# One transformer layer with causal grouped-query attention and routed top-two experts

A Trainium2 kernel in raw Bass, and a series of changes to it. Each change is traced through the code, then its result is given.

`plan()` writes one global list of steps, `order`, and every engine walks that list and executes its own share of each step. The engines are ordered only by semaphores: compute instructions add 1, each DMA adds 16, and `slot` turns a running index into a semaphore name and a threshold. Queries and keys are split into three bf16 parts, stored to DRAM in `parts`, and loaded into one of three SBUF buffers in `stack`, where six part products of 16 features fill 96 partitions; head group 0 is loaded by `first_stack`, group 1 by a `stack` step planned before the loop over head groups, and the others by `stack` steps planned two groups ahead. For each head group a `max` pass finds the row maxima, `maxT` negates them, splits them in two and loads them into rows 96 and 97 of the buffer, and then `score`, the exponential and `pv` follow. The attention output is normalised, projected and routed, and the expert blocks are added into the output by indirect DMA.

## The inputs

The reference program's inputs, by name, type and shape:

~~~text
L0_attn_x: float32 [4, 1024, 256]
L0_attn_W_theta: float32 [64, 256]
L0_attn_W_phi: float32 [64, 256]
L0_attn_W_g: float32 [256, 256]
L0_ffn_ln1_w: float32 [256]
L0_ffn_ln2_w: float32 [256]
L0_ffn_wqkv: float32 [384, 256]
L0_ffn_wo: float32 [256, 256]
L0_ffn_gate_w: float32 [8, 256]
L0_ffn_w13: float32 [8, 1024, 256]
L0_ffn_w2: float32 [8, 256, 512]
~~~

## The kernel

This version passes the check below. Parts that the changes do not touch are left out, as marked.

~~~python
from contextlib import ExitStack
import numpy as np
import concourse.bass as bass
from concourse import mybir
F32 = mybir.dt.float32
BF16 = mybir.dt.bfloat16
I32 = mybir.dt.int32
U32 = mybir.dt.uint32
ALU = mybir.AluOpType
ACT = mybir.ActivationFunctionType
AX = mybir.AxisListType
P = 128
NBATCH, SEQ, D = 4, 1024, 256
KD = D // P
TPB = SEQ // P
NTILE = NBATCH * TPB
LATENT = 64
NH, NKV, HD = 16, 4, 16
GRP = NH // NKV
QK = (NH + NKV) * HD
QKV = (NH + 2 * NKV) * HD
NE, TOPK, FFN = 8, 2, 512
KF = FFN // P
EPS = 1e-5
CH = 512
QR = SEQ // CH
TPR = CH // P
THETA = 10000.0
HK = NKV * HD // 2
KPARTS = (3, 2, 1)
STACK = sum(KPARTS) * HD
NMAX = 2
MASKED = -1e38
NSTACK = 3
GROUPS = ((0, 1, 2), (3,))
RW = D + 2
NOWHERE = 1 << 20
PAD_BLOCKS = 4
NROW = max(len(g) for g in GROUPS) * TPB
NBLK, NYOUT = 7, 4
def n_blocks(batches):
    return (TOPK * len(batches) * SEQ + NE * (P - 1)) // P
NB = [n_blocks(g) for g in GROUPS]
WORK = [(gi, c) for gi in range(len(GROUPS)) for c in range(NB[gi])]
HEAD_GROUPS = [(b, g) for b in range(NBATCH) for g in range(NKV)]
def max_units(r):
    units = []
    for jj in range(TPR):
        j = r * TPR + jj
        if r:
            units += [(j, 0, CH, [hh], False, 0) for hh in range(GRP)]
        w = (jj + 1) * P
        nh = {1: 4, 2: 2}.get(jj + 1, 1)
        units += [(j, r * CH, w, list(range(h0, h0 + nh)), True, 1 if r else 0) for h0 in range(0, GRP, nh)]
    return units
RSQRT_STEPS = 12
def route_steps(gi):
    nt = len(GROUPS[gi]) * TPB
    return 1 + 4 * nt + 5, 3 + NE + 14 + NE
def plan():
    order = []
    count = {}
    def put(step):
        order.append(step)
        count[step[0]] = count.get(step[0], 0) + 1
    def pause(n):
        for _ in range(n):
            yield None
    def advance(gen):
        step = next(gen, False)
        if step:
            put(step)
        return step is not False
    def drain(gen):
        while advance(gen):
            pass
# ... lines 77 to 120 left out
    def max_pass(b, g, r):
        for u in range(len(max_units(r))):
            yield ("max", b, g, r, u)
        yield from pause(3)
        yield ("maxT", b, g, r)
    held, norms = [], []
    def attend(b, g, r):
        nk = (r + 1) * TPR
        for kt in range(nk):
            for hh in range(GRP):
                yield ("score", b, g, r, kt, hh)
            if kt >= r * TPR:
                put(("mask", b, g, r, kt))
            held.append(("pv", b, g, r, kt))
            if len(held) > 1:
                yield held_pv()
        yield None
    def held_pv():
        step = held.pop(0)
        _, b, g, r, kt = step
        if kt == (r + 1) * TPR - 1:
            norms.append(normalise(b, g, r))
        return step
    def normalise(b, g, r):
        n = (b * NKV + g) * QR + r
        yield ("sums", b, g, r)
        yield from pause(11)
        yield ("recip", b, g, r)
        while count.get("norm", 0) < n:
            yield None
        yield ("spread", b, g, r)
        yield from pause(23)
        yield ("norm", b, g, r)
    def advance_norms():
        for q in list(norms):
            if not advance(q):
                norms.remove(q)
# ... lines 158 to 173 left out
    def closing(b):
        while count.get("norm", 0) < (b + 1) * NKV * QR:
            yield None
        yield from pause(8)
        yield from close(b)
    def route(gi):
        before, after = route_steps(gi)
        for i in range(before):
            yield ("route", gi, i)
        yield ("rank", gi)
        for i in range(before, before + after):
            yield ("route", gi, i)
        for s in range(TOPK):
            yield ("weight", gi, s)
            for c in range(len(GROUPS[gi]) * TPB):
                yield ("scatter", gi, s, c)
                yield from pause((6, 1)[gi])
    def weights():
        for k in range(KD):
            for x in range(NE):
                yield ("w13", k, x)
        while count.get("base", 0) < (NBATCH - 1) * TPB:
            yield None
        for x in range(EARLY):
            yield ("w2", x)
    def fill_rows():
        for gi in range(len(GROUPS)):
            for i in range(-(-NB[gi] // PAD_BLOCKS)):
                yield ("fill", gi, i)
    def sides(b):
        if b:
            yield from closing(b - 1)
        if b + 1 < NBATCH:
            yield from project(b + 1)
        else:
            yield from route(0)
            for x in range(EARLY, NE):
                yield ("w2", x)
    put(("pair",))
    drain(project(0))
    put(("stack", 0, 1))
    drain(max_pass(0, 0, 0))
    late, filling = max_pass(0, 0, 1), fill_rows()
    for _ in range(10):
        advance(late)
    background = weights()
    def first_group():
        yield from attend(0, 0, 0)
        while advance(late):
            pass
        yield from attend(0, 0, 1)
    def both(b, g):
        for r in range(QR):
            yield from attend(b, g, r)
    def both_max(b, g):
        for r in range(QR):
            yield from max_pass(b, g, r)
    for n, (b, g) in enumerate(HEAD_GROUPS):
        if g == 0:
            side, side_rate = sides(b), {0: 1.0, NBATCH - 1: 3.0}.get(b, 1.8)
        work = both(b, g) if n else first_group()
        ahead = both_max(*HEAD_GROUPS[n + 1]) if n + 1 < len(HEAD_GROUPS) else iter(())
        ahead_due = side_due = 0.0
        for k, step in enumerate(work):
            if step:
                put(step)
            if n == 0 and (advance(late) or advance(late)):
                continue
            if b == NBATCH - 1 and k % 8 == 0:
                advance(background)
            if k % 20 == 0:
                advance(filling)
            ahead_due += 0.83
            side_due += side_rate
            while ahead_due >= 1:
                advance(ahead)
                ahead_due -= 1
            while side_due >= 1:
                advance(side)
                side_due -= 1
            advance_norms()
            if k == 45 and n + 2 < len(HEAD_GROUPS):
                if g == 2 and b + 1 < NBATCH:
                    drain(side)
                put(("stack", *HEAD_GROUPS[n + 2]))
        drain(ahead)
    while held:
        put(held_pv())
    drain(side)
    drain(background)
    put(("experts",))
    def last_side():
        yield from closing(NBATCH - 1)
        yield from route(1)
    def experts():
        n = len(WORK)
        for w in range(4):
            put(("fetch", w))
        put(("blockT", 0))
        for w in range(n + 1):
            if w < n:
                put(("up", w, 0))
                yield w
            if w >= 1:
                put(("gatedT", w - 1))
            if w + 1 < n:
                put(("blockT", w + 1))
            if w < n:
                yield w
                put(("up", w, 1))
                yield w
            if w >= 1:
                put(("down", w - 1))
            if w + 4 < n:
                put(("fetch", w + 4))
            yield w
    side, side_due = last_side(), 0.0
    for w in experts():
        advance_norms()
# ... lines 293 to 299 left out
EARLY = (KD * D * 2 + KD * QKV + TPB * D + TPB * NKV * 32 + 2 * CH) // (KF * D)
class Queue:
    def __init__(self, engine, sem):
        self.engine, self.sem, self.passed = engine, sem, {}
    def wait_ge(self, name, n):
        if n > self.passed.get(name, 0):
            self.passed[name] = n
            self.engine.wait_ge(self.sem[name], n)
def slot(name, depth, m, parts=1):
    return f"{name}{m % depth}", 16 * parts * (m // depth + 1)
def mega_kernel(nc, x, wtheta, wphi, wgT, ln1, ln2, wqkvT, woT, gateT, w13T, w2T,
                rope_q, rope_k, eye, tri, ids, out):
    with ExitStack() as ctx:
# ... lines 313 to 317 left out
        def sb(name, shape, dt=F32):
            return ctx.enter_context(nc.sbuf_tensor(name, shape, dt))[:]
        def carve(mem, sizes):
            at, views = 0, []
            for n in sizes:
                views.append(mem[:, at:at + n])
                at += n
            assert at <= mem.shape[1], (at, mem.shape)
            return views
        def grid(view, a):
            return view.rearrange("p (a b) -> p a b", a=a)
# ... lines 329 to 397 left out
        def hot(gi):
            return routing[gi][6].bitcast(BF16)[:, 0:len(GROUPS[gi]) * TPB * NE]
        def places(gi):
            nt = len(GROUPS[gi]) * TPB
            wk, wts = routing[gi][8], routing[gi][7]
            return (wk[:, 0:nt], wk[:, nt:2 * nt]), (wts[:, 0:nt], wts[:, nt:2 * nt])
        bank = [ctx.enter_context(nc.psum_tensor(f"bank{i}", [P, CH], F32))[:] for i in range(8)]
# ... lines 405 to 414 left out
        for step in order:
            if step[0] == "experts":
                banks, taken = [6, 7], 0
            if step[0] not in emptied or step[0] == "gram" and step[2]:
                continue
            i = banks[taken % len(banks)]
            taken += 1
            turn[step] = bank[i], free.get(i)
            free[i] = emptied[step[0]](step)
        recips = nc.dram_tensor("recips", [NBATCH * NKV * QR, GRP, CH], F32, kind="Internal").ap()
        parts = [nc.dram_tensor(f"qk_parts{b}", [3, QK, SEQ], BF16, kind="Internal").ap() for b in range(NBATCH)]
        rows = [nc.dram_tensor(f"routed{i}", [n * P, RW], F32, kind="Internal").ap() for i, n in enumerate(NB)]
# ... lines 427 to 429 left out
        def kview(w):
            return w.rearrange("(k p) n -> p k n", p=P)
        def q_rows(b, qp):
            return parts[b][qp, 0:NH * HD, :].rearrange("(i g h) t -> g i h t", g=NKV, h=GRP)
        names = ["load_eye", "load_latent", "load_wg", "load_wqkv", "load_rope", "load_tri", "load_ids", "load_ln2", "load_wo", "load_gate",
                 "x_half0", "x_half1", "set", "ids2", "first_stack0", "first_stack1", "stack0", "stack1", "stack2",
                 "pair_mm", "xnT_mm", "gram_mm", "square_mm", "x1_mm", "hT_mm", "v_mm", "k_mm", "q1_mm", "q2_mm", "max_mm", "maxT_mm",
                 "score_mm", "pv_mm", "wo_mm", "h2T_mm", "gate_mm", "rank_mm", "blockT_mm", "up_mm", "gatedT_mm", "down_mm",
                 "pair_out", "xnT_out", "gram_out", "square_out", "hT_out", "v_out", "split_hi", "split_mid", "exp", "pv_out", "h2T_out",
                 "weight_exp", "silu", "gatedT_out",
                 "const", "wqkv", "stats", "aggr", "norm1", "xn", "x1", "stats2", "aggr2", "norm2", "h", "rope", "split_sum", "split_res", "split_lo",
                 "max", "mxc", "neg", "recip", "norm", "x2", "stats3", "aggr3", "norm3", "h2", "logits", "route", "rank_out", "weight",
                 "blockT_out", "gated", "y", "mask", "base", "add_out"]
        for name, depth in (("split_store", 4), ("max_load", 2), ("sums_load", 2), ("recips_store", 2), ("spread", 2), ("pack", 2),
                            ("base_store", 4), ("w13_load", 4), ("w2_load", 4), ("block_load", 6), ("pad_store", 2), ("scatter", 6)):
            names += [f"{name}{i}" for i in range(depth)]
        sem = {n: ctx.enter_context(nc.semaphore(n)) for n in names}
        def buffer_loaded(q, b, g, r):
            n = b * NKV + g
            if n == 0:
                for c in range(r + 1):
                    q.wait_ge(f"first_stack{c}", 16 * (len(KPARTS) + sum(KPARTS)))
            else:
                q.wait_ge(f"stack{n % NSTACK}", 16 * 2 * len(KPARTS) * (n // NSTACK + (n % NSTACK > 0)))
        def landed(q, name, depth, n):
            for m in range(max(n - depth, 0), n):
                q.wait_ge(*slot(name, depth, m))
        def split_unit(b, c, u):
            return (b * QR + c) * 3 + u
        def chunk(b, g, r):
            return (b * NKV + g) * QR + r
        def scatters(gi):
            return sum(TOPK * len(g) * TPB for g in GROUPS[:gi + 1])
        def routed(gi, part):
            n = sum(sum(route_steps(i)) for i in range(gi))
            first, second = route_steps(gi)
            return n + {"hot": first, "places": first + 3 + NE + 14, "all": first + second}[part]
        block = ctx.enter_context(nc.Block())
        @block.sync
        def _(e):
            q = Queue(e, sem)
            def load_x(b):
                for i in range(2):
                    half = slice(i * TPB // 2, (i + 1) * TPB // 2)
                    q.wait_ge(f"x_half{i}", 16 * b)
                    if b > 1:
                        landed(q, "base_store", 4, (b - 1) * TPB)
                    e.dma_start(x1[b % 2][:, half], x_v[b][:, half]).then_inc(sem[f"x_half{i}"], 16)
# ... lines 478 to 483 left out
            e.dma_start(ln1_s, ln1.rearrange("(k p) -> p k", p=P), allow_slow_non_contiguous=True).then_inc(sem["load_wqkv"], 16)
            for dst, src in ((cosT, rope_q[0]), (sinT, rope_q[1]), (cosK[0:NKV * HD, :], rope_k[0]), (sinK[0:NKV * HD, :], rope_k[1])):
                e.dma_start(dst, src).then_inc(sem["load_rope"], 16)
            e.dma_start(tri_in.rearrange("p (a b) -> p a b", a=2), tri).then_inc(sem["load_tri"], 16)
# ... lines 488 to 491 left out
            def projected():
                q.wait_ge("square_mm", last["square"])
                q.wait_ge("v_mm", last["v"])
                q.wait_ge("q2_mm", last["q2_mm"])
                q.wait_ge("split_lo", last["k_mm"] * 3)
                q.wait_ge("rope", 7 * last["k_mm"])
                landed(q, "split_store", 4, last["k_mm"] * 3)
            for step in order:
                stage, *at = step
                if stage == "load_x" and at[0]:
                    load_x(at[0])
                elif stage == "split" and at[3] == 4:
                    b, c, u, _ = at
                    m, cols = split_unit(b, c, u), slice(c * CH, (c + 1) * CH)
                    r0, n = ((NH * HD, 2 * HK), (0, P), (P, P))[u]
                    q.wait_ge(*slot("split_store", 4, m - 4))
                    q.wait_ge("split_mid", m + 1)
                    q.wait_ge("split_lo", m + 1)
                    e.dma_start(parts[b][:, r0:r0 + n, cols].rearrange("s r t -> r s t"), splits[m % 2][0:n]).then_inc(sem[f"split_store{m % 4}"], 16)
                elif stage == "first_stack":
                    c, = at
                    cols, to = slice(c * CH, (c + 1) * CH), 0
                    landed(q, "split_store", 4, 3 * (c + 1))
                    for qp, nk in enumerate(KPARTS):
                        e.dma_start(stack[0][to:to + nk * HD, GRP, cols], parts[0][0:nk, NH * HD:QK:NKV, cols]).then_inc(sem[f"first_stack{c}"], 16)
                        for _ in range(nk):
                            e.dma_start(stack[0][to:to + HD, 0:GRP, cols], q_rows(0, qp)[0][:, :, cols]).then_inc(sem[f"first_stack{c}"], 16)
                            to += HD
                elif stage == "stack":
                    b, g = at
                    n, to = b * NKV + g, 0
                    s = stack[n % NSTACK]
                    landed(q, "split_store", 4, 3 * QR * (b + 1))
                    if n >= NSTACK:
                        done = n - NSTACK
                        q.wait_ge("score_mm", nth["score", done // NKV, done % NKV, QR - 1, SEQ // P - 1, GRP - 1])
                        q.wait_ge("max_mm", nth["max", done // NKV, done % NKV, QR - 1, len(max_units(QR - 1)) - 1])
                    for qp, nk in enumerate(KPARTS):
                        rows_to = slice(to, to + nk * HD)
                        to += nk * HD
                        e.dma_start(s[rows_to, 0:GRP, :].rearrange("p h t -> p (h t)"),
                                    q_rows(b, qp)[g].rearrange("i h t -> i (h t)").unsqueeze(0).broadcast_to([nk, HD, GRP * SEQ])
                                    ).then_inc(sem[f"stack{n % NSTACK}"], 16)
                        e.dma_start(s[rows_to, GRP, :], parts[b][0:nk, NH * HD + g:QK:NKV, :]).then_inc(sem[f"stack{n % NSTACK}"], 16)
                elif stage == "maxT":
                    b, g, r = at
                    m, s = chunk(b, g, r), stack[(b * NKV + g) % NSTACK]
                    q.wait_ge(*slot("max_load", 2, m - 2, 8))
                    q.wait_ge("neg", 3 * nth[step])
                    for c in range(NMAX):
                        for hh in range(GRP):
                            e.dma_start(s[STACK + c:STACK + c + 1, hh, r * CH:(r + 1) * CH], mneg_parts[hh * TPR:(hh + 1) * TPR, c, :]
                                        ).then_inc(sem[f"max_load{m % 2}"], 16)
                elif stage == "sums":
                    m = chunk(*at)
                    q.wait_ge("pv_out", m + 1)
                    q.wait_ge(*slot("recips_store", 2, m - 2))
                    e.dma_start(sums[m % 2], heads_out[m % 2][HD:P:32, :]).then_inc(sem[f"sums_load{m % 2}"], 16)
                elif stage == "recip":
                    m = chunk(*at)
                    q.wait_ge("recip", m + 1)
                    e.dma_start(recips[m].rearrange("h (p c) -> (h p) c", c=sums[0].shape[1]), sums[m % 2]).then_inc(sem[f"recips_store{m % 2}"], 16)
                elif stage == "spread":
                    m = chunk(*at)
                    q.wait_ge(*slot("recips_store", 2, m))
                    q.wait_ge("const", 4)
                    q.wait_ge("norm", m)
                    e.dma_start(recip_rows, recips[m].unsqueeze(1).broadcast_to([GRP, 32, CH])).then_inc(sem[f"spread{m % 2}"], 16)
                elif stage == "norm":
                    b, g, r = at
                    m = chunk(b, g, r)
                    k, row = divmod(g * GRP * HD, P)
                    q.wait_ge("norm", m + 1)
                    q.wait_ge(*slot("pack", 2, m - 2, GRP))
                    q.wait_ge("wo_mm", TPB * b)
                    for hh in range(GRP):
                        e.dma_start(attnT[row + hh * HD:row + (hh + 1) * HD, k, r * CH:(r + 1) * CH], heads_out[m % 2][32 * hh:32 * hh + HD, :]
                                    ).then_inc(sem[f"pack{m % 2}"], 16)
                elif stage == "base":
                    b, j = at
                    m = b * TPB + j
                    q.wait_ge(*slot("base_store", 4, m - 4))
                    q.wait_ge("base", m + 1)
                    e.dma_start(out_t[m], x1[b % 2][:, j]).then_inc(sem[f"base_store{m % 4}"], 16)
                elif stage == "fill":
                    gi, i = at
                    m = nth[step] - 1
                    to = rows[gi].rearrange("(n p) c -> p n c", p=P)[:, i * PAD_BLOCKS:min((i + 1) * PAD_BLOCKS, NB[gi])]
                    q.wait_ge(*slot("pad_store", 2, m - 2))
                    q.wait_ge("set", 2)
                    e.dma_start(to, pad.unsqueeze(1).broadcast_to([P, to.shape[1], RW])).then_inc(sem[f"pad_store{m % 2}"], 16)
                elif stage == "w13":
                    k, ex = at
                    m = nth[step] - 1
                    projected()
                    q.wait_ge(*slot("w13_load", 4, m - 4))
                    e.dma_start(w13_s[:, k, ex * 2 * FFN:(ex + 1) * 2 * FFN], w13T[k * P:(k + 1) * P, ex, :]).then_inc(sem[f"w13_load{m % 4}"], 16)
                elif stage == "w2":
                    ex, = at
                    m = nth[step] - 1
                    projected()
                    q.wait_ge(*slot("w2_load", 4, m - 4))
                    landed(q, "base_store", 4, (NBATCH - 1) * TPB)
                    q.wait_ge("pv_mm", nth["pv", NBATCH - 2, NKV - 1, QR - 1, SEQ // P - 1])
                    if ex >= EARLY:
                        q.wait_ge("route", routed(0, "all"))
# ... lines 598 to 603 left out
                elif stage == "fetch":
# ... lines 605 to 607 left out
                    if w >= 6:
                        q.wait_ge(*slot("block_load", 6, w - 6))
                    if w >= NBLK:
                        q.wait_ge("blockT_mm", w - NBLK + 1)
                        q.wait_ge("y", w - NBLK + 1)
                        q.wait_ge("add_out", 16 * (w - NBLK + 1))
                    e.dma_start(blocks[w % NBLK], rows[gi][c * P:(c + 1) * P, :]).then_inc(sem[f"block_load{w % 6}"], 16)
            q.wait_ge("add_out", 16 * len(WORK))
            landed(q, "base_store", 4, NTILE)
        @block.gpsimd
        def _(e):
            q = Queue(e, sem)
            made = 0
            def setting():
                nonlocal made
                q.wait_ge("set", made)
                made += 1
# ... lines 625 to 631 left out
            for v in v1:
                setting()
                e.memset(v[:, :, :, HD:HD + 1], 1.0).then_inc(sem["set"], 1)
            for s in stack:
                setting()
                e.memset(s[STACK:STACK + NMAX, GRP, :], 1.0).then_inc(sem["set"], 1)
            setting()
            q.wait_ge("load_ids", 16)
# ... lines 640 to 646 left out
            for step in order:
# ... lines 648 to 678 left out
                elif stage == "scatter":
                    gi, s, c = at
                    m = nth[step] - 1
                    t = GROUPS[gi][0] * TPB + c
                    q.wait_ge(*slot("scatter", 6, m - 6))
                    q.wait_ge("weight", nth["weight", gi, s])
                    landed(q, "pad_store", 2, sum(-(-n // PAD_BLOCKS) for n in NB[:gi + 1]))
# ... lines 686 to 688 left out
                elif stage == "down":
# ... lines 690 to 694 left out
                    e.indirect_dma_start(out_rows, bass.IndirectOffsetOnAxis(ap=blocks[w % NBLK].bitcast(I32)[:, D:D + 1], axis=0), youts[w % NYOUT], None,
                                         bounds_check=NBATCH * SEQ - 1, oob_is_err=False, compute_op=ALU.add).then_inc(sem["add_out"], 16)
            q.wait_ge("add_out", 16 * len(WORK))
        @block.scalar
        def _(e):
            q = Queue(e, sem)
            for step in order:
# ... lines 702 to 720 left out
                elif stage == "v":
# ... lines 722 to 724 left out
                    if b > 1:
                        q.wait_ge("pv_mm", nth["pv", b - 2, NKV - 1, QR - 1, SEQ // P - 1])
                    e.activation(v1[b % 2][:, :, :, 0:HD], turn[step][0].rearrange("p (t g c) -> p t g c", t=TPB, g=NKV), ACT.Copy
                                 ).then_inc(sem["v_out"], 1)
                elif stage == "split" and at[3] in (1, 3):
                    b, c, u, i = at
                    m, n = split_unit(b, c, u), (2 * HK, P, P)[u]
                    if i == 1:
                        q.wait_ge("split_sum", m + 1)
                        q.wait_ge(*slot("split_store", 4, m - 2))
                        e.activation(splits[m % 2][0:n, 0], qk32[0:n], ACT.Copy).then_inc(sem["split_hi"], 1)
                    else:
                        q.wait_ge("split_res", m + 1)
                        e.activation(splits[m % 2][0:n, 1], qres[0:n], ACT.Copy).then_inc(sem["split_mid"], 1)
                elif stage == "score":
# ... lines 740 to 742 left out
                    q.wait_ge("pv_mm", m - 1)
                    e.activation(probs[m % 2][:, hh, q0:CH], turn[step][0][:, q0:CH], ACT.Exp, scale=float(HD) ** -0.5).then_inc(sem["exp"], 1)
                elif stage == "pv":
                    b, g, r, kt = at
                    if kt == (r + 1) * TPR - 1:
                        m = chunk(b, g, r)
                        q.wait_ge("pv_mm", nth[step])
                        q.wait_ge(*slot("pack", 2, m - 2, GRP))
                        e.activation(heads_out[m % 2], pv_bank, ACT.Copy).then_inc(sem["pv_out"], 1)
                elif stage == "h2T":
# ... lines 753 to 771 left out
        def _(e):
            q = Queue(e, sem)
            made = {}
            def in_chain(name):
                q.wait_ge(name, made.get(name, 0))
                made[name] = made.get(name, 0) + 1
# ... lines 778 to 798 left out
            def norm1(b):
                q.wait_ge("aggr", TPB * (b + 1))
                yield from rsqrt("norm1", rt[:, 0], mv[:, :, 1], rt[:, 1], rt[:, 2], rt[:, 3])
# ... lines 802 to 818 left out
            def norm3(b):
                q.wait_ge("aggr3", TPB * (b + 1))
                in_chain("norm3")
                e.tensor_tensor(rt[:, 4], mv[:, :, 0], mv[:, :, 0], ALU.mult).then_inc(sem["norm3"], 1)
                yield
                in_chain("norm3")
                e.tensor_tensor(rt[:, 4], rt[:, 4], mv[:, :, 1], ALU.add).then_inc(sem["norm3"], 1)
                yield
                yield from rsqrt("norm3", rstd2, rt[:, 4], rt[:, 1], rt[:, 2], rt[:, 3])
            def route(gi):
# ... lines 829 to 840 left out
                else:
                    q.wait_ge("rope", 7 * NBATCH * QR)
                    landed(q, "pad_store", 2, last["fill"])
                in_chain(n)
# ... lines 845 to 861 left out
                in_chain(n)
                e.tensor_tensor(e1v, iota_e, q1.unsqueeze(2).broadcast_to([P, nt, NE]), ALU.is_equal).then_inc(sem[n], 1)
                yield
                in_chain(n)
                e.tensor_tensor(e2v, iota_e, q2.unsqueeze(2).broadcast_to([P, nt, NE]), ALU.is_equal).then_inc(sem[n], 1)
                yield
                in_chain(n)
# ... lines 869 to 915 left out
                in_chain(n)
                e.scalar_tensor_tensor(posv, startb.unsqueeze(1).broadcast_to([P, nt, NE]), float(P), posv, ALU.mult, ALU.add).then_inc(sem[n], 1)
                yield
                in_chain(n)
# ... lines 920 to 948 left out
            def go_on(make, *key):
                if (make, key) not in chains:
                    chains[make, key] = make(*key)
                next(chains[make, key])
            for step in order:
# ... lines 954 to 981 left out
                elif stage == "x1":
# ... lines 983 to 985 left out
                    q.wait_ge("xn", TPB * (b + 1))
                    e.tensor_tensor(to, grid(turn[step][0], 2), to, ALU.add).then_inc(sem["x1"], 1)
                elif stage == "stats2":
                    b, j = at
# ... lines 990 to 1006 left out
                elif stage == "k_mm":
# ... lines 1008 to 1012 left out
                    q.wait_ge("split_sum", n)
                    e.tensor_tensor(rot1[0:2 * HK], bk[0:2 * HK, :], cosK[0:2 * HK, cols], ALU.mult).then_inc(sem["rope"], 1)
                    e.tensor_tensor(rot2[lo], bk[hi, :], sinK[lo, cols], ALU.mult).then_inc(sem["rope"], 1)
                    e.tensor_tensor(rot2[hi], bk[lo, :], sinK[hi, cols], ALU.mult).then_inc(sem["rope"], 1)
                elif stage == "q2_mm":
                    b, c = at
# ... lines 1019 to 1022 left out
                    q.wait_ge("split_sum", n - 1)
                    e.tensor_tensor(rot3, first, cosT[:, cols], ALU.mult).then_inc(sem["rope"], 1)
                    e.tensor_tensor(rot4, second, sinT[:, cols], ALU.mult).then_inc(sem["rope"], 1)
                    q.wait_ge("split_sum", n + 1)
                    e.tensor_tensor(rot1, second, cosT[:, cols], ALU.mult).then_inc(sem["rope"], 1)
                    e.tensor_tensor(rot2, first, sinT[:, cols], ALU.mult).then_inc(sem["rope"], 1)
                elif stage == "split" and at[0] == 0 and at[3] in (0, 4):
                    b, c, u, i = at
                    m, n = split_unit(b, c, u), (2 * HK, P, P)[u]
                    r1, r2 = rots[u == 1]
                    sp3 = splits[m % 2]
                    if i == 0:
                        q.wait_ge("rope", 7 * (b * QR + c) + (3, 5, 7)[u])
                        q.wait_ge("split_res", m)
                        e.tensor_tensor(qk32[0:n], r1[0:n], r2[0:n], (ALU.add, ALU.subtract, ALU.add)[u]).then_inc(sem["split_sum"], 1)
                    else:
                        q.wait_ge("split_mid", m + 1)
                        e.tensor_tensor(sp3[0:n, 2], qres[0:n], sp3[0:n, 1], ALU.subtract).then_inc(sem["split_lo"], 1)
                elif stage == "max":
                    b, g, r, u = at
                    j, k0, w, hs, diag, half = max_units(r)[u]
                    to = mx[:, half, :].rearrange("p (h j) -> p h j", h=GRP)[:, hs[0]:hs[-1] + 1, j % TPR]
                    q.wait_ge("max_mm", nth[step])
                    m = chunk(b, g, r)
                    q.wait_ge("maxT_mm", m if r else m - 1)
                    q.wait_ge("mxc", m // QR)
                    e.tensor_reduce(to, turn[step][0][:, 0:len(hs) * w].rearrange("p (h k) -> p h k", h=len(hs)), AX.X, ALU.max).then_inc(sem["max"], 1)
                elif stage == "maxT":
                    b, g, r = at
                    m, bk = chunk(b, g, r), turn[step][0]
                    if r:
                        q.wait_ge("max", nth["max", b, g, r, len(max_units(r)) - 1])
                        q.wait_ge("maxT_mm", m)
                        e.tensor_tensor(mxc, mx[:, 0], mx[:, 1], ALU.max).then_inc(sem["mxc"], 1)
                    q.wait_ge("maxT_mm", m + 1)
                    e.tensor_scalar(mneg, bk[0:16, 0:P], -1.0, None, ALU.mult).then_inc(sem["neg"], 1)
                    q.wait_ge("neg", 3 * m + 1)
                    if m:
                        q.wait_ge(*slot("max_load", 2, m - 1, 8))
                    e.tensor_copy(mneg_parts[:, 0], mneg).then_inc(sem["neg"], 1)
                    q.wait_ge("neg", 3 * m + 2)
                    e.tensor_tensor(mneg_parts[:, 1], mneg, mneg_parts[:, 0], ALU.subtract).then_inc(sem["neg"], 1)
                elif stage == "recip":
                    m = chunk(*at)
                    q.wait_ge(*slot("sums_load", 2, m))
                    e.reciprocal(sums[m % 2], sums[m % 2]).then_inc(sem["recip"], 1)
                elif stage == "norm":
                    m = chunk(*at)
                    q.wait_ge(*slot("spread", 2, m))
                    e.tensor_tensor(heads_out[m % 2], heads_out[m % 2], recip_rows, ALU.mult).then_inc(sem["norm"], 1)
                elif stage == "wo":
                    b, j = at
                    o, t = b % 2, b * TPB + j
                    hr = hrow[:, t % NROW, 0:D]
                    q.wait_ge("norm2", (2 * RSQRT_STEPS + 4) * (b + 1))
                    q.wait_ge("x2", 2 * t)
                    e.tensor_scalar(yrow, x1[o][:, j], mean1[:, o, j:j + 1], rstd[:, o, j:j + 1], ALU.subtract, ALU.mult).then_inc(sem["x2"], 1)
# ... lines 1080 to 1086 left out
                    q.wait_ge("x2", 2 * t + 2)
                    q.wait_ge("aggr2", TPB * min(b + 2, NBATCH))
                    e.bn_stats(st[:, j], hr).then_inc(sem["stats3"], 1)
                elif stage == "aggr3":
# ... lines 1091 to 1140 left out
        def _(e):
            q = Queue(e, sem)
            offset = {}
            for step in order:
# ... lines 1145 to 1199 left out
                elif stage == "v":
# ... lines 1201 to 1203 left out
                    for j in range(TPB):
                        for k in range(KD):
                            m = e.matmul(bk[:, j * NKV * HD:(j + 1) * NKV * HD], hT[:, k, j * P:(j + 1) * P], wqkv_s[:, k, QK:QKV],
                                         start=(k == 0), stop=(k == KD - 1))
                    m.then_inc(sem["v_mm"], 1)
                elif stage in ("k_mm", "q1_mm", "q2_mm"):
                    b, c = at
                    r0, n = {"k_mm": (NH * HD, 2 * HK), "q1_mm": (0, P), "q2_mm": (P, P)}[stage]
                    q.wait_ge("hT_out", TPB // 2 * (b + 1))
                    q.wait_ge("wqkv", KD)
# ... lines 1214 to 1216 left out
                elif stage == "max":
                    b, g, r, u = at
                    j, k0, w, hs, diag, _ = max_units(r)[u]
                    s = stack[(b * NKV + g) % NSTACK]
                    buffer_loaded(q, b, g, r)
                    q.wait_ge("const", 4)
                    for c, hh in enumerate(hs):
                        m = e.matmul(bk[:, c * w:(c + 1) * w], s[0:STACK, hh, j * P:(j + 1) * P], s[0:STACK, GRP, k0:k0 + w], start=True, stop=not diag)
                        if diag:
                            m = e.matmul(bk[:, (c + 1) * w - P:(c + 1) * w], identb, causal, start=False, stop=True)
                    m.then_inc(sem["max_mm"], 1)
                elif stage == "maxT":
                    b, g, r = at
                    if r:
                        q.wait_ge("mxc", b * NKV + g + 1)
                    else:
                        q.wait_ge("max", nth["max", b, g, r, len(max_units(r)) - 1])
                    e.transpose(bk[0:16, 0:P], mxc if r else mx[:, 0], ident).then_inc(sem["maxT_mm"], 1)
                elif stage == "score":
                    b, g, r, kt, hh = at
                    q0, s = max(kt * P - r * CH, 0), stack[(b * NKV + g) % NSTACK]
                    q.wait_ge(*slot("max_load", 2, chunk(b, g, r), 8))
                    q.wait_ge("set", 9)
                    e.matmul(bk[:, q0:CH], s[0:STACK + NMAX, GRP, kt * P:(kt + 1) * P], s[0:STACK + NMAX, hh, r * CH + q0:(r + 1) * CH],
                             start=True, stop=True).then_inc(sem["score_mm"], 1)
                elif stage == "pv":
                    b, g, r, kt = at
                    q0, nk, pb = max(kt * P - r * CH, 0), (r + 1) * TPR, probs[(nth[step] - 1) % 2]
                    q.wait_ge("exp", nth["score", b, g, r, kt, GRP - 1])
                    if kt >= r * TPR:
                        q.wait_ge("mask", nth["mask", b, g, r, kt])
                    q.wait_ge("v_out", b + 1)
                    if kt == 0:
                        q.wait_ge("pv_out", chunk(b, g, r))
                    for hh in range(GRP):
                        m = e.matmul(pv_bank[32 * hh:32 * hh + 32, q0:CH], v1[b % 2][:, kt, g, :], pb[:, hh, q0:CH], start=(kt == 0), stop=(kt == nk - 1))
                    m.then_inc(sem["pv_mm"], 1)
                elif stage == "wo":
                    b, j = at
                    for m in (NKV * QR * (b + 1) - 2, NKV * QR * (b + 1) - 1):
                        q.wait_ge(*slot("pack", 2, m, GRP))
                    q.wait_ge("load_wo", 16)
                    for k in range(KD):
# ... lines 1260 to 1281 left out
                elif stage == "experts":
                    q.wait_ge("exp", last["score"])
                    q.wait_ge("pv_out", NBATCH * NKV * QR)
                    q.wait_ge("max", last["max"])
                    q.wait_ge("neg", 3 * last["maxT"])
                    q.wait_ge("x2", 2 * (NBATCH - 1) * TPB)
                    q.wait_ge("logits", (NBATCH - 1) * TPB)
                    q.wait_ge("h2T_out", (NBATCH - 1) * TPB)
                    q.wait_ge("rank_out", 2)
                    q.wait_ge("rope", 7 * NBATCH * QR)
                elif stage == "blockT":
                    w, = at
                    q.wait_ge(*slot("block_load", 6, w))
                    for k in range(KD):
                        m = e.transpose(bk[:, k * P:(k + 1) * P], blocks[w % NBLK][:, k * P:(k + 1) * P], ident)
# ... lines 1297 to 1329 left out
def rope_tables():
    inv_freq = (np.float32(1.0) / np.power(np.float32(THETA), np.arange(0, HD, 2, dtype=np.float32) / np.float32(HD))).astype(np.float32)
    freqs = (np.arange(SEQ, dtype=np.float32)[:, None] * inv_freq[None, :]).T
    cos, sin = np.cos(freqs), np.sin(freqs)
    q = np.stack([np.repeat(a, NH, axis=0) for a in (cos, sin)])
    k = np.stack([np.repeat(np.concatenate(a), NKV, axis=0) for a in ((cos, cos), (-sin, sin))])
    return np.ascontiguousarray(q), np.ascontiguousarray(k)
def kernel(L0_attn_x, L0_attn_W_theta, L0_attn_W_phi, L0_attn_W_g, L0_ffn_ln1_w, L0_ffn_ln2_w,
# ... lines 1338 to 1340 left out
    def lay(a):
        return np.ascontiguousarray(np.asarray(a))
# ... lines 1343 to 1357 left out
    args = [nc.dram_tensor(k, v.shape, mybir.dt.from_np(v.dtype), kind="ExternalInput").ap() for k, v in ins.items()]
    out = nc.dram_tensor("out_0", [NBATCH, SEQ, D], F32, kind="ExternalOutput").ap()
# ... lines 1360 to 1363 left out
~~~

## The check

Each version is built for the chip and then run in the instruction-level simulator with its race detector on. The run must end, and the outputs must be finite and agree with the reference within bounds. A version can fail by a data race (a PSUM bank conflict among them), a semaphore race, a deadlock, NaN or inf, wrong values, a read of memory that it has not written, or a refusal by the build. The simulator fills memory that was never written with NaN and refuses most reads of bytes that still belong to an earlier tile.

## Change 1, to the kernel above

This one passes the check and is taken as given; a later change starts from it.

~~~diff
--- before.py
+++ after.py
@@ -1058,7 +1058,7 @@
                     e.tensor_scalar(mneg, bk[0:16, 0:P], -1.0, None, ALU.mult).then_inc(sem["neg"], 1)
                     q.wait_ge("neg", 3 * m + 1)
                     if m:
-                        q.wait_ge(*slot("max_load", 2, m - 1, 8))
+                        q.wait_ge(*slot("max_load", 2, m - 1, NMAX * GRP))
                     e.tensor_copy(mneg_parts[:, 0], mneg).then_inc(sem["neg"], 1)
                     q.wait_ge("neg", 3 * m + 2)
                     e.tensor_tensor(mneg_parts[:, 1], mneg, mneg_parts[:, 0], ALU.subtract).then_inc(sem["neg"], 1)
~~~

## Change 2, on top of change 1

~~~diff
--- before.py
+++ after.py
@@ -237,6 +237,10 @@
         for k, step in enumerate(work):
             if step:
                 put(step)
+            if k == (45 if g == 2 else 6) and n + 2 < len(HEAD_GROUPS):
+                if g == 2 and b + 1 < NBATCH:
+                    drain(side)
+                put(("stack", *HEAD_GROUPS[n + 2]))
             if n == 0 and (advance(late) or advance(late)):
                 continue
             if b == NBATCH - 1 and k % 8 == 0:
@@ -252,10 +256,6 @@
                 advance(side)
                 side_due -= 1
             advance_norms()
-            if k == 45 and n + 2 < len(HEAD_GROUPS):
-                if g == 2 and b + 1 < NBATCH:
-                    drain(side)
-                put(("stack", *HEAD_GROUPS[n + 2]))
         drain(ahead)
     while held:
         put(held_pv())
@@ -529,14 +529,15 @@
                     for qp, nk in enumerate(KPARTS):
                         rows_to = slice(to, to + nk * HD)
                         to += nk * HD
+                        e.dma_start(s[rows_to, GRP, :], parts[b][0:nk, NH * HD + g:QK:NKV, :].rearrange("s i t -> i s t")
+                                    ).then_inc(sem[f"stack{n % NSTACK}"], 16)
                         e.dma_start(s[rows_to, 0:GRP, :].rearrange("p h t -> p (h t)"),
-                                    q_rows(b, qp)[g].rearrange("i h t -> i (h t)").unsqueeze(0).broadcast_to([nk, HD, GRP * SEQ])
+                                    q_rows(b, qp)[g].rearrange("i h t -> i (h t)").unsqueeze(1).broadcast_to([HD, nk, GRP * SEQ])
                                     ).then_inc(sem[f"stack{n % NSTACK}"], 16)
-                        e.dma_start(s[rows_to, GRP, :], parts[b][0:nk, NH * HD + g:QK:NKV, :]).then_inc(sem[f"stack{n % NSTACK}"], 16)
                 elif stage == "maxT":
                     b, g, r = at
                     m, s = chunk(b, g, r), stack[(b * NKV + g) % NSTACK]
-                    q.wait_ge(*slot("max_load", 2, m - 2, 8))
+                    q.wait_ge(*slot("max_load", 2, m - 2, NMAX * GRP))
                     q.wait_ge("neg", 3 * nth[step])
                     for c in range(NMAX):
                         for hh in range(GRP):
@@ -1235,7 +1236,7 @@
                 elif stage == "score":
                     b, g, r, kt, hh = at
                     q0, s = max(kt * P - r * CH, 0), stack[(b * NKV + g) % NSTACK]
-                    q.wait_ge(*slot("max_load", 2, chunk(b, g, r), 8))
+                    q.wait_ge(*slot("max_load", 2, chunk(b, g, r), NMAX * GRP))
                     q.wait_ge("set", 9)
                     e.matmul(bk[:, q0:CH], s[0:STACK + NMAX, GRP, kt * P:(kt + 1) * P], s[0:STACK + NMAX, hh, r * CH + q0:(r + 1) * CH],
                              start=True, stop=True).then_inc(sem["score_mm"], 1)
~~~

The `stack` step is planned right after `put(step)`, at `k == 6` unless `g == 2`; its DMAs run K first with rows ordered `i s`, and two 8s become `NMAX * GRP`. Two things are to be checked: whether the query and `GRP` rows of each `stack` buffer pair the same feature on each partition, and whether the `stack` waits are met by steps planned before that point.

For one `qp`, `.rearrange("s i t -> i s t")` makes the feature the slower source axis, so row i * nk + s of `rows_to` receives feature i of K part s. `unsqueeze(1).broadcast_to([HD, nk, GRP * SEQ])` repeats each query feature `nk` times in a row, so that partition also receives feature i of query part `qp`. The blocks take 48, 32 and 16 partitions, 96 in all, and the matmul sums the same products in another order. Six DMAs still add 96, the unit in `buffer_loaded`, and `NMAX * GRP` is 2 * 4 = 8.

In head group n the step loads group n + 2. From n = 1 it waits for the last `score` and `max` of group n - 1, both planned before group n's loop began. For the splits, g 0 and 1 load their own batch, g 2 runs `drain(side)` directly before, and g 3 comes after that drain. At n = 0 the step precedes `continue`, after `drain(project(0))`. All engines walk `order` and these waits point backwards in it, so no circle forms.

Verdict: it passes the check.

Result: the version passed the check.

## Change 3, on top of change 2

~~~diff
--- before.py
+++ after.py
@@ -448,7 +448,7 @@
             n = b * NKV + g
             if n == 0:
                 for c in range(r + 1):
-                    q.wait_ge(f"first_stack{c}", 16 * (len(KPARTS) + sum(KPARTS)))
+                    q.wait_ge(f"first_stack{c}", 16 * len(KPARTS) * (1 + GRP))
             else:
                 q.wait_ge(f"stack{n % NSTACK}", 16 * 2 * len(KPARTS) * (n // NSTACK + (n % NSTACK > 0)))
         def landed(q, name, depth, n):
@@ -513,10 +513,13 @@
                     cols, to = slice(c * CH, (c + 1) * CH), 0
                     landed(q, "split_store", 4, 3 * (c + 1))
                     for qp, nk in enumerate(KPARTS):
-                        e.dma_start(stack[0][to:to + nk * HD, GRP, cols], parts[0][0:nk, NH * HD:QK:NKV, cols]).then_inc(sem[f"first_stack{c}"], 16)
-                        for _ in range(nk):
-                            e.dma_start(stack[0][to:to + HD, 0:GRP, cols], q_rows(0, qp)[0][:, :, cols]).then_inc(sem[f"first_stack{c}"], 16)
-                            to += HD
+                        rows_to = slice(to, to + nk * HD)
+                        to += nk * HD
+                        e.dma_start(stack[0][rows_to, GRP, cols], parts[0][0:nk, NH * HD:QK:NKV, cols].rearrange("s i t -> i s t")
+                                    ).then_inc(sem[f"first_stack{c}"], 16)
+                        for hh in range(GRP):
+                            e.dma_start(stack[0][rows_to, hh, cols], q_rows(0, qp)[0][:, hh, cols].unsqueeze(1).broadcast_to([HD, nk, CH])
+                                        ).then_inc(sem[f"first_stack{c}"], 16)
                 elif stage == "stack":
                     b, g = at
                     n, to = b * NKV + g, 0
@@ -537,7 +540,7 @@
                 elif stage == "maxT":
                     b, g, r = at
                     m, s = chunk(b, g, r), stack[(b * NKV + g) % NSTACK]
-                    q.wait_ge(*slot("max_load", 2, m - 2, NMAX * GRP))
+                    q.wait_ge(*slot("max_load", 2, m - 2, 8))
                     q.wait_ge("neg", 3 * nth[step])
                     for c in range(NMAX):
                         for hh in range(GRP):
~~~

The `first_stack` loads now order rows `i s` and send queries one DMA per head, with the count in `buffer_loaded` changed to match, and one `NMAX * GRP` returns to 8. Two things are to be checked: whether `16 * len(KPARTS) * (1 + GRP)` equals all increments of each `first_stack` semaphore, and whether query and `GRP` rows of `stack[0]` hold the same feature on each partition.

One `first_stack` step passes three times through `KPARTS`. Each pass issues one K DMA and four query DMAs from `for hh in range(GRP)`, so 15 DMAs add 240 to `first_stack{c}`. The wait is 16 * 3 * (1 + 4) = 240. The Trainium skill's page "DMA: Bandwidth & Descriptors" says that only the full count means all data has landed; 240 is the full count, so no part of the 15 DMAs can meet it. At r = 0 the `max` matmuls wait for c = 0 and read columns below 512; at r = 1 they wait for both halves.

`rows_to` covers 48, 32 and 16 partitions in turn. Inside it the K source, reordered to `i s t`, puts feature i of part s on row i * nk + s. The query source for one `hh` has 16 features, and `broadcast_to([HD, nk, CH])` repeats each `nk` times, so that row also holds feature i of the query. Both matmul operands therefore agree on every partition. The 8 in the sync engine's wait equals `NMAX * GRP`, 2 * 4.

Verdict: it passes the check.

Result: the version passed the check.

## Change 4, to the kernel above

This one passes the check and is taken as given; a later change starts from it.

~~~diff
--- before.py
+++ after.py
@@ -1235,7 +1235,7 @@
                 elif stage == "score":
                     b, g, r, kt, hh = at
                     q0, s = max(kt * P - r * CH, 0), stack[(b * NKV + g) % NSTACK]
-                    q.wait_ge(*slot("max_load", 2, chunk(b, g, r), 8))
+                    q.wait_ge(*slot("max_load", 2, chunk(b, g, r), NMAX * GRP))
                     q.wait_ge("set", 9)
                     e.matmul(bk[:, q0:CH], s[0:STACK + NMAX, GRP, kt * P:(kt + 1) * P], s[0:STACK + NMAX, hh, r * CH + q0:(r + 1) * CH],
                              start=True, stop=True).then_inc(sem["score_mm"], 1)
~~~

## Change 5, on top of change 2

~~~diff
--- before.py
+++ after.py
@@ -237,10 +237,6 @@
         for k, step in enumerate(work):
             if step:
                 put(step)
-            if k == (45 if g == 2 else 6) and n + 2 < len(HEAD_GROUPS):
-                if g == 2 and b + 1 < NBATCH:
-                    drain(side)
-                put(("stack", *HEAD_GROUPS[n + 2]))
             if n == 0 and (advance(late) or advance(late)):
                 continue
             if b == NBATCH - 1 and k % 8 == 0:
@@ -256,6 +252,10 @@
                 advance(side)
                 side_due -= 1
             advance_norms()
+            if k == (45 if g == 2 else 6) and n + 2 < len(HEAD_GROUPS):
+                if g == 2 and b + 1 < NBATCH:
+                    drain(side)
+                put(("stack", *HEAD_GROUPS[n + 2]))
         drain(ahead)
     while held:
         put(held_pv())
@@ -448,7 +448,7 @@
             n = b * NKV + g
             if n == 0:
                 for c in range(r + 1):
-                    q.wait_ge(f"first_stack{c}", 16 * (len(KPARTS) + sum(KPARTS)))
+                    q.wait_ge(f"first_stack{c}", 16 * len(KPARTS) * (1 + GRP))
             else:
                 q.wait_ge(f"stack{n % NSTACK}", 16 * 2 * len(KPARTS) * (n // NSTACK + (n % NSTACK > 0)))
         def landed(q, name, depth, n):
@@ -513,10 +513,13 @@
                     cols, to = slice(c * CH, (c + 1) * CH), 0
                     landed(q, "split_store", 4, 3 * (c + 1))
                     for qp, nk in enumerate(KPARTS):
-                        e.dma_start(stack[0][to:to + nk * HD, GRP, cols], parts[0][0:nk, NH * HD:QK:NKV, cols]).then_inc(sem[f"first_stack{c}"], 16)
-                        for _ in range(nk):
-                            e.dma_start(stack[0][to:to + HD, 0:GRP, cols], q_rows(0, qp)[0][:, :, cols]).then_inc(sem[f"first_stack{c}"], 16)
-                            to += HD
+                        rows_to = slice(to, to + nk * HD)
+                        to += nk * HD
+                        e.dma_start(stack[0][rows_to, GRP, cols], parts[0][0:nk, NH * HD:QK:NKV, cols].rearrange("s i t -> i s t")
+                                    ).then_inc(sem[f"first_stack{c}"], 16)
+                        for hh in range(GRP):
+                            e.dma_start(stack[0][rows_to, hh, cols], q_rows(0, qp)[0][:, hh, cols].unsqueeze(1).broadcast_to([HD, nk, CH])
+                                        ).then_inc(sem[f"first_stack{c}"], 16)
                 elif stage == "stack":
                     b, g = at
                     n, to = b * NKV + g, 0
~~~

The `stack` step moves to the end of the loop body, after `advance_norms()`, and the `first_stack` loads take `i s` row order, one query DMA per head and a new count. Two things are to be checked: whether every head group from the third on gets its `stack` step before its `max` steps, and whether `buffer_loaded` waits for exactly the `first_stack` increments issued.

`late` is `max_pass(0, 0, 1)`: 27 `max` units, three pauses and `maxT`, 31 entries, ten of them taken up front. `attend(0, 0, 0)` yields 16 scores, three `pv` and one `None`, k = 0 to 19, and each takes one of the 21 left, so `continue` runs at every one. At n = 0 the `stack` test asks for k == 6 and now stands below that `continue`. `("stack", 0, 2)` is never planned.

In group 1 `ahead_due` is 1.66 at k = 1, so after two scores the tensor engine meets `max` of (0, 2) and waits for `stack2` >= 96. The next DMAs on `stack2` belong to (1, 1), whose step waits for the last `score_mm` of (0, 2): the circle closes. Two scores of `kt` 0 stay behind it, so `exp` stops at 48 + 2 of the 52 needed. The held `pv` of chunk 1 also stays behind, so the sync engine's `sums` wait for `pv_out` 2 never passes.

`buffer_loaded` itself is exact for `first_stack`: 3 * (1 + 4) DMAs, 240 increments. The kernel hangs on the missing step.

Verdict: it deadlocks.

Result: the version deadlocked.

~~~text
DeadlockException: Deadlock detected!
simulate(): machine quiescent with 60 timeline(s) still parked — deadlock:
  core 0 I-1642: parked on SemWait { wait: SyncWait { sync_type: semaphore, id: 149, ant_name: Some("exp"), wait_mode: sem_ge_imm, wait_value: Some(52), wait_reg: None }, receive_overhead_ns: 35 }
  core 0 I-1644: parked on DeviceAcquire { device: Engine { engine: Pool, component: WAIT_STAGE }, role: OTHER, parts: DeviceParts { mask: 65535, mode: 0 } }
  core 0 I-1646: parked on DeviceAcquire { device: Engine { engine: Pool, component: WAIT_STAGE }, role: OTHER, parts: DeviceParts { mask: 65535, mode: 0 } }
  core 0 I-1648: parked on DeviceAcquire { device: Engine { engine: Pool, component: WAIT_STAGE }, role: OTHER, parts: DeviceParts { mask: 65535, mode: 0 } }
[cut]
~~~

## Change 6, on top of change 2

~~~diff
--- before.py
+++ after.py
@@ -448,7 +448,7 @@
             n = b * NKV + g
             if n == 0:
                 for c in range(r + 1):
-                    q.wait_ge(f"first_stack{c}", 16 * (len(KPARTS) + sum(KPARTS)))
+                    q.wait_ge(f"first_stack{c}", 16 * len(KPARTS) * (1 + GRP))
             else:
                 q.wait_ge(f"stack{n % NSTACK}", 16 * 2 * len(KPARTS) * (n // NSTACK + (n % NSTACK > 0)))
         def landed(q, name, depth, n):
@@ -513,10 +513,13 @@
                     cols, to = slice(c * CH, (c + 1) * CH), 0
                     landed(q, "split_store", 4, 3 * (c + 1))
                     for qp, nk in enumerate(KPARTS):
-                        e.dma_start(stack[0][to:to + nk * HD, GRP, cols], parts[0][0:nk, NH * HD:QK:NKV, cols]).then_inc(sem[f"first_stack{c}"], 16)
-                        for _ in range(nk):
-                            e.dma_start(stack[0][to:to + HD, 0:GRP, cols], q_rows(0, qp)[0][:, :, cols]).then_inc(sem[f"first_stack{c}"], 16)
-                            to += HD
+                        rows_to = slice(to, to + nk * HD)
+                        to += nk * HD
+                        e.dma_start(stack[0][rows_to, GRP, cols], parts[0][0:nk, NH * HD:QK:NKV, cols].rearrange("s i t -> i s t")
+                                    ).then_inc(sem[f"first_stack{c}"], 16)
+                        for hh in range(GRP):
+                            e.dma_start(stack[0][rows_to, hh, cols], q_rows(0, qp)[0][:, hh, cols].unsqueeze(1).broadcast_to([HD, nk, CH])
+                                        ).then_inc(sem[f"first_stack{c}"], 16)
                 elif stage == "stack":
                     b, g = at
                     n, to = b * NKV + g, 0
~~~

The `first_stack` loads now write rows in `i s` order and send the queries one DMA per head, and `buffer_loaded` waits for `16 * len(KPARTS) * (1 + GRP)`. Two things are to be checked: whether query and `GRP` rows of `stack[0]` carry the same feature on each partition, and whether that count equals the increments issued on each `first_stack` semaphore.

Take `qp` = 1, where `nk` is 2 and `rows_to` is partitions 48 to 79. The K source is reordered from `s i t` to `i s t`, so feature 5 of K part 1 lands on row 48 + 5 * 2 + 1 = 59. The query source `q_rows(0, qp)[0][:, hh, cols]` has 16 features; `unsqueeze(1).broadcast_to([HD, nk, CH])` writes each twice in a row, so rows 58 and 59 of every head hold query feature 5. The same rule, row i * nk + s, holds for `nk` 3 and 1. Query and `GRP` rows carry one feature per partition, and the `max` and `score` matmuls add matching products.

Per `qp` the loop now issues one K DMA and `GRP` = 4 query DMAs on `first_stack{c}`. Three values of `qp` make 15 DMAs of 16, which is 240, and `16 * len(KPARTS) * (1 + GRP)` is 16 * 3 * 5 = 240. The wait can be met, and it passes only when all 15 have finished, so no `max` matmul reads bytes that are still being written.

Verdict: it passes the check.

Result: the version passed the check.

## Change 7, on top of change 4

~~~diff
--- before.py
+++ after.py
@@ -237,6 +237,10 @@
         for k, step in enumerate(work):
             if step:
                 put(step)
+            if k == (45 if g == 2 else 6) and n + 2 < len(HEAD_GROUPS):
+                if g == 2 and b + 1 < NBATCH:
+                    drain(side)
+                put(("stack", *HEAD_GROUPS[n + 2]))
             if n == 0 and (advance(late) or advance(late)):
                 continue
             if b == NBATCH - 1 and k % 8 == 0:
@@ -252,10 +256,6 @@
                 advance(side)
                 side_due -= 1
             advance_norms()
-            if k == 45 and n + 2 < len(HEAD_GROUPS):
-                if g == 2 and b + 1 < NBATCH:
-                    drain(side)
-                put(("stack", *HEAD_GROUPS[n + 2]))
         drain(ahead)
     while held:
         put(held_pv())
@@ -448,7 +448,7 @@
             n = b * NKV + g
             if n == 0:
                 for c in range(r + 1):
-                    q.wait_ge(f"first_stack{c}", 16 * (len(KPARTS) + sum(KPARTS)))
+                    q.wait_ge(f"first_stack{c}", 16 * len(KPARTS) * (1 + GRP))
             else:
                 q.wait_ge(f"stack{n % NSTACK}", 16 * 2 * len(KPARTS) * (n // NSTACK + (n % NSTACK > 0)))
         def landed(q, name, depth, n):
@@ -513,10 +513,13 @@
                     cols, to = slice(c * CH, (c + 1) * CH), 0
                     landed(q, "split_store", 4, 3 * (c + 1))
                     for qp, nk in enumerate(KPARTS):
-                        e.dma_start(stack[0][to:to + nk * HD, GRP, cols], parts[0][0:nk, NH * HD:QK:NKV, cols]).then_inc(sem[f"first_stack{c}"], 16)
-                        for _ in range(nk):
-                            e.dma_start(stack[0][to:to + HD, 0:GRP, cols], q_rows(0, qp)[0][:, :, cols]).then_inc(sem[f"first_stack{c}"], 16)
-                            to += HD
+                        rows_to = slice(to, to + nk * HD)
+                        to += nk * HD
+                        e.dma_start(stack[0][rows_to, GRP, cols], parts[0][0:nk, NH * HD:QK:NKV, cols].rearrange("s i t -> i s t")
+                                    ).then_inc(sem[f"first_stack{c}"], 16)
+                        for hh in range(GRP):
+                            e.dma_start(stack[0][rows_to, hh, cols], q_rows(0, qp)[0][:, hh, cols].unsqueeze(1).broadcast_to([HD, nk, CH])
+                                        ).then_inc(sem[f"first_stack{c}"], 16)
                 elif stage == "stack":
                     b, g = at
                     n, to = b * NKV + g, 0
~~~

The `stack` step is planned right after `put(step)`, at `k == 6` unless `g == 2`, and `first_stack` loads take `i s` row order with one query DMA per head and a new count. Two things are to be checked: whether each buffer in `stack` pairs query and `GRP` rows by feature under its own loads, and whether steps planned before each `stack` step satisfy its waits.

`stack[0]` is filled for group 0 by `first_stack`, where both sources run `i s`: K through `.rearrange("s i t -> i s t")`, queries through `unsqueeze(1)`, so row i * nk + s holds feature i in both. The `stack` step keeps `s i` for both: K unchanged, queries through `unsqueeze(0)`, so row s * 16 + i holds feature i in both. Each `stack` load rewrites all 96 rows and all columns, and for n >= `NSTACK` it first waits for the last `score_mm` and `max_mm` of the group in that buffer, so the two orders never meet in one matmul. `first_stack{c}` gets 3 * (1 + 4) DMAs, 240, the number awaited.

At n = 0, k = 6 the step precedes `continue`, so `("stack", 0, 2)` is planned; it follows `drain(project(0))` and has no reuse wait. Later, group n loads n + 2 and waits for scores and maxima of n - 1, all planned before group n started. A load for the next batch is first planned at g 2, directly after `drain(side)` exhausts `project(b + 1)`. Each wait looks back in `order`, so the engines advance.

Verdict: it passes the check.

Result: the version passed the check.

## Change 8, on top of change 7

~~~diff
--- before.py
+++ after.py
@@ -532,14 +532,15 @@
                     for qp, nk in enumerate(KPARTS):
                         rows_to = slice(to, to + nk * HD)
                         to += nk * HD
+                        e.dma_start(s[rows_to, GRP, :], parts[b][0:nk, NH * HD + g:QK:NKV, :].rearrange("s i t -> i s t")
+                                    ).then_inc(sem[f"stack{n % NSTACK}"], 16)
                         e.dma_start(s[rows_to, 0:GRP, :].rearrange("p h t -> p (h t)"),
-                                    q_rows(b, qp)[g].rearrange("i h t -> i (h t)").unsqueeze(0).broadcast_to([nk, HD, GRP * SEQ])
+                                    q_rows(b, qp)[g].rearrange("i h t -> i (h t)").unsqueeze(1).broadcast_to([HD, nk, GRP * SEQ])
                                     ).then_inc(sem[f"stack{n % NSTACK}"], 16)
-                        e.dma_start(s[rows_to, GRP, :], parts[b][0:nk, NH * HD + g:QK:NKV, :]).then_inc(sem[f"stack{n % NSTACK}"], 16)
                 elif stage == "maxT":
                     b, g, r = at
                     m, s = chunk(b, g, r), stack[(b * NKV + g) % NSTACK]
-                    q.wait_ge(*slot("max_load", 2, m - 2, 8))
+                    q.wait_ge(*slot("max_load", 2, m - 2, NMAX * GRP))
                     q.wait_ge("neg", 3 * nth[step])
                     for c in range(NMAX):
                         for hh in range(GRP):
@@ -1061,7 +1062,7 @@
                     e.tensor_scalar(mneg, bk[0:16, 0:P], -1.0, None, ALU.mult).then_inc(sem["neg"], 1)
                     q.wait_ge("neg", 3 * m + 1)
                     if m:
-                        q.wait_ge(*slot("max_load", 2, m - 1, 8))
+                        q.wait_ge(*slot("max_load", 2, m - 1, NMAX * GRP))
                     e.tensor_copy(mneg_parts[:, 0], mneg).then_inc(sem["neg"], 1)
                     q.wait_ge("neg", 3 * m + 2)
                     e.tensor_tensor(mneg_parts[:, 1], mneg, mneg_parts[:, 0], ALU.subtract).then_inc(sem["neg"], 1)
@@ -1238,7 +1239,7 @@
                 elif stage == "score":
                     b, g, r, kt, hh = at
                     q0, s = max(kt * P - r * CH, 0), stack[(b * NKV + g) % NSTACK]
-                    q.wait_ge(*slot("max_load", 2, chunk(b, g, r), NMAX * GRP))
+                    q.wait_ge(*slot("max_load", 2, chunk(b, g, r), 8))
                     q.wait_ge("set", 9)
                     e.matmul(bk[:, q0:CH], s[0:STACK + NMAX, GRP, kt * P:(kt + 1) * P], s[0:STACK + NMAX, hh, r * CH + q0:(r + 1) * CH],
                              start=True, stop=True).then_inc(sem["score_mm"], 1)
~~~

The `stack` stage now loads K before the queries with rows in `i s` order, and the `max_load` waits swap 8 and `NMAX * GRP` in three places. Two things are to be checked: whether query and `GRP` rows on each partition of the `stack` buffer hold the same feature, and whether each changed `parts` argument equals the DMAs one `maxT` step counts on `max_load`.

For `qp` = 0, `nk` is 3 and `rows_to` is partitions 0 to 47. Reordered to `i s t`, the K source puts feature 7 of part 2 on row 7 * 3 + 2 = 23. The query source, through `unsqueeze(1).broadcast_to([HD, nk, GRP * SEQ])`, puts query feature 7 on rows 21 to 23, for all four heads. Row i * nk + s therefore pairs equal features in every block. Only the DRAM side is reordered; the destinations keep their partition slices. Issuing K first changes no count: six DMAs add 96 to the same semaphore, and `buffer_loaded` asks for all of them.

One `maxT` step loops over `NMAX` = 2 and `GRP` = 4 and issues 8 DMAs, 128 increments on `max_load{m % 2}`. All three changed arguments are 8. The sync engine waits for chunk m - 2 before it adds to that semaphore again, the vector engine waits for m - 1 before `tensor_copy` overwrites `mneg_parts`, and the tensor engine waits for chunk m before `score` reads rows 96 and 97. Each threshold is a full count of its chunk.

Verdict: it passes the check.

Result: the version passed the check.
